# A change to a kernel

A Trainium2 kernel in Tile. Each change is traced through the code before it is run; then its result is given, and at the end why.

## The inputs

The reference program's inputs, by name, type and shape:

~~~text
L0_attn_u: float32 [8, 512, 256]
L0_attn_in_proj_w: float32 [1552, 256]
L0_attn_conv_w: float32 [1024, 1, 4]
L0_attn_conv_b: float32 [1024]
L0_attn_dt_bias: float32 [8]
L0_attn_A_log: float32 [8]
L0_attn_D: float32 [8]
L0_attn_fc_D_w: float32 [8, 512]
L0_attn_norm_w: float32 [512]
L0_attn_out_proj_w: float32 [256, 512]
L0_ffn_Wr: float32 [256, 8]
L0_ffn_br: float32 [8]
L0_ffn_W1: float32 [8, 256, 1024]
L0_ffn_b1: float32 [8, 1024]
L0_ffn_W2: float32 [8, 1024, 256]
L0_ffn_b2: float32 [8, 256]
L1_attn_Wq: float32 [256, 256]
L1_attn_Wk: float32 [256, 256]
L1_attn_Wv: float32 [256, 256]
L1_attn_Wo: float32 [256, 256]
L1_attn_W_down_kv: float32 [256, 64]
L1_attn_W_up_k: float32 [64, 256]
L1_attn_W_up_v: float32 [64, 256]
L1_ffn_router_w: float32 [8, 256]
L1_ffn_router_b: float32 [8]
L1_ffn_experts_inter: float32 [7, 256, 1024]
L1_ffn_experts_out: float32 [7, 1024, 256]
~~~

## The kernel

This version passes the check below. Parts that the changes do not touch are left out, as marked.

~~~python
from contextlib import ExitStack
import concourse.bass as bass
import concourse.tile as tile
from concourse import mybir
from concourse._compat import with_exitstack
from concourse.masks import make_identity
FP = mybir.dt.float32
I32 = mybir.dt.int32
AF = mybir.ActivationFunctionType
ALU = mybir.AluOpType
AX = mybir.AxisListType
PSUM = bass.MemoryType.PSUM
DRAM = bass.MemoryType.DRAM
P = 128
B, S, DM = 8, 512, 256
NT = B * S
NTILE = NT // P
TPB = S // P
KC = DM // P
EPS = 1e-5
DI, NH, HD, DS = 512, 8, 64, 128
HC = DI // P
NXBC = 8
NE, FF = 8, 1024
FC = FF // P
NBLK = (NT + NE * (P - 1)) // P
CAP = NT // NE
NE1 = NE - 1
NSLOT1 = NE1 * CAP
HALF = CAP // 2
# ... lines 31 to 36 left out
def bc(ap, axis, shape):
    return ap.unsqueeze(axis).to_broadcast(shape)
@with_exitstack
def tile_kernel(ctx: ExitStack, tc: tile.TileContext, t, out: bass.AP):
    nc = tc.nc
    V, A, G, T, Y = nc.vector, nc.scalar, nc.gpsimd, nc.tensor, nc.sync
    const = ctx.enter_context(tc.tile_pool(name="const", bufs=1))
    dram = ctx.enter_context(tc.tile_pool(name="dram", bufs=1, space=DRAM))
    def ctile(name, shape, dtype=FP, pool=None):
        return (pool or const).tile(shape, dtype, name=name, tag=name)
    def load(name, shape, pool=None):
        w = ctile("w_" + name, shape, pool=pool)
        Y.dma_start(out=w, in_=t[name])
        return w
# ... lines 51 to 69 left out
    G.iota(iota_b, pattern=[[1, NBLK]], base=0, channel_multiplier=0, allow_small_or_imprecise_dtypes=True)
    zero = ctile("zero", [P, DM])
    G.memset(zero, 0.0)
    xd0 = dram.tile([NBLK * P, DM], FP, name="xd0", tag="xd0")
    yd0 = dram.tile([NBLK * P, DM], FP, name="yd0", tag="yd0")
    xd1 = dram.tile([NSLOT1, DM], FP, name="xd1", tag="xd1")
    yd1 = dram.tile([NSLOT1 + 1, DM], FP, name="yd1", tag="yd1")
    x1 = dram.tile([NT, DM], FP, name="x1", tag="x1")
    xtd = dram.tile([B, P, KC, S], FP, name="xtd", tag="xtd")
    exd = dram.tile([B, 2, NH, S], FP, name="exd", tag="exd")
# ... lines 80 to 92 stand in the diff
            for c in range(TPB):
                st = pool.tile([P, 6], FP, name="st", tag="st", bufs=4)
                V.bn_stats(st, x[:, c, :])
                V.bn_aggr(mv[:, c, :], st)
            ve = pool.tile([P, TPB], FP, name="ve", tag="ve")
            V.tensor_scalar(ve, mv[:, :, 1], EPS, None, ALU.add)
            rs = rsqrt(pool, ve, [P, TPB])
            for c in range(TPB):
                V.tensor_scalar(
                    xn[:, b * TPB + c, :], x[:, c, :], mv[:, c, 0:1], rs[:, c : c + 1], ALU.subtract, ALU.mult
# ... lines 103 to 113 stand in the diff
                        pp[:, c, :], xT[:, k, c * P : (c + 1) * P], w_proj[:, k, :],
                        start=(k == 0), stop=(k == KC - 1),
                    )
            V.tensor_copy(proj[:, b * TPB : (b + 1) * TPB, :], pp)
    def rsqrt(pool, v, shape):
        sq = pool.tile(shape, FP, name="rq_s", tag="rq_s")
        A.activation(sq, v, AF.Sqrt)
        r = pool.tile(shape, FP, name="rq_r", tag="rq_r")
        V.reciprocal(r, sq)
        h = pool.tile(shape, FP, name="rq_h", tag="rq_h")
# ... lines 124 to 129 left out
    def softmax_experts(pool, logits, bias):
# ... lines 131 to 137 left out
        V.reciprocal(m, m)
        V.tensor_tensor(pr, pr, bc(m, 2, E3), ALU.mult)
        return pr
    def first_max(pool, pr, tag):
        m = pool.tile([P, NTILE], FP, name="fm_m" + tag, tag="fm_m" + tag)
        V.tensor_reduce(m, pr, AX.X, ALU.max)
        oh = pool.tile(E3, FP, name="fm_o" + tag, tag="fm_o" + tag)
        V.tensor_tensor(oh, pr, bc(m, 2, E3), ALU.is_equal)
        V.tensor_tensor(oh, oh, bc(iota_e, 1, E3), ALU.mult)
        i = pool.tile([P, NTILE], FP, name="fm_i" + tag, tag="fm_i" + tag)
# ... lines 148 to 158 stand in the diff
        cum = total
        sh = 1
        while sh < NTILE:
            nxt = pool.tile(E3, FP, name="rk_c", tag="rk_c", bufs=2)
            V.tensor_copy(nxt[:, 0:sh, :], cum[:, 0:sh, :])
            V.tensor_tensor(nxt[:, sh:, :], cum[:, sh:, :], cum[:, : NTILE - sh, :], ALU.add)
            cum = nxt
            sh *= 2
        rank = pool.tile(E3, FP, name="rk_r", tag="rk_r")
        V.tensor_tensor(rank, cum, total, ALU.subtract)
        V.tensor_tensor(rank, rank, pre.rearrange("p (t e) -> p t e", e=NE), ALU.add)
        n = pool.tile([P, NE], FP, name="rk_n", tag="rk_n")
        V.tensor_copy(n, cum[:, NTILE - 1, :])
        return rank, n
    def slots_of(pool, oh, where, tag):
        pick = pool.tile(E3, FP, name="so_p", tag="so_p")
        V.tensor_tensor(pick, oh, where, ALU.mult)
        s = pool.tile([P, NTILE], FP, name="so_s" + tag, tag="so_s" + tag)
        V.tensor_reduce(s, pick, AX.X, ALU.add)
# ... lines 178 to 203 stand in the diff
    slot0 = l0c.tile([P, NTILE], I32, name="slot0", tag="slot0")
# ... lines 205 to 236 stand in the diff
        V.tensor_reduce(nb, over, AX.X, ALU.add)
        end = big.tile([P, NE], FP, name="end", tag="end")
        V.tensor_copy(end, nb)
        for e in range(1, NE):
            V.tensor_tensor(end[:, e : e + 1], end[:, e : e + 1], end[:, e - 1 : e], ALU.add)
        first = big.tile([P, NE], FP, name="first", tag="first")
        V.tensor_tensor(first, end, nb, ALU.subtract)
        V.tensor_scalar(first, first, float(P), None, ALU.mult)
        V.tensor_tensor(rank, rank, bc(first, 1, E3), ALU.add)
        V.tensor_copy(slot0, slots_of(big, oh, rank, "a"))
        B3 = [P, NBLK, NE - 1]
        past = big.tile(B3, FP, name="past", tag="past")
        V.tensor_tensor(past, bc(end[:, : NE - 1], 1, B3), bc(iota_b, 2, B3), ALU.is_le)
        be = big.tile([P, NBLK], FP, name="be", tag="be")
        V.tensor_reduce(be, past, AX.X, ALU.add)
        V.tensor_scalar(be, be, float(P), pidx, ALU.mult, ALU.add)
        V.tensor_copy(w_idx, be)
        for i in range(NTILE):
            G.indirect_dma_start(
# ... lines 256 to 319 stand in the diff
                w = e2.tile([P, n], FP, name=name, tag=name, bufs=bufs)
                G.indirect_dma_start(
                    out=w, out_offset=None, in_=t[name], bounds_check=NE * P - 1, oob_is_err=False,
                    in_offset=bass.IndirectOffsetOnAxis(ap=w_idx[:, j : j + 1], axis=0),
                )
                got.append(w)
            return got
        def blocks():
            got = fetch(0)
            for j in range(NBLK):
                xd, w1, w2, b12 = got
# ... lines 331 to 342 stand in the diff
                        f = half * FC // 2 + i
                        for k in range(KC):
                            T.matmul(
                                hp[:, i, :], w1[:, k * FF + f * P : k * FF + (f + 1) * P],
                                xdT[:, k * P : (k + 1) * P], start=(k == 0), stop=(k == KC - 1),
# ... lines 348 to 354 stand in the diff
                    yield
                yp = bank("y_ps", [P, DM], "e")
                for f in range(FC):
                    T.matmul(
                        yp, hT[f // 4][:, f % 4, :], w2[:, f * DM : (f + 1) * DM], start=(f == 0), stop=(f == FC - 1)
# ... lines 360 to 362 left out
                yo = e2.tile([P, DM], FP, name="yo", tag="yo")
                V.tensor_tensor(yo, yp, b12[:, FC:], ALU.add)
                Y.dma_start(out=yd0[j * P : (j + 1) * P, :], in_=yo)
                yield
# ... lines 367 to 375 stand in the diff
                    bounds_check=NBLK * P - 1, oob_is_err=False,
                )
                held.append((i, xi, yg))
                yield
                if i:
                    add(*held.pop(0))
            add(*held.pop(0))
        def add(i, xi, yg):
            V.scalar_tensor_tensor(xi, yg, gate[:, i : i + 1], xi, ALU.mult, ALU.add)
            Y.dma_start(out=x1[i * P : (i + 1) * P, :], in_=xi)
        class Batch:
            def __init__(self, b):
                self.b = b
            def load(self):
                self.xT = p2.tile([P, KC, S], FP, name="xT", tag="xT")
                Y.dma_start(out=self.xT, in_=xtd[self.b])
            def project(self, o):
                pj = bank("pj", [P, S])
                for k in range(KC):
                    T.matmul(
                        pj, w_in[:, k, o * P : (o + 1) * P], self.xT[:, k, :], start=(k == 0), stop=(k == KC - 1)
                    )
                return pj
            def conv(self, q, out_):
# ... lines 400 to 420 stand in the diff
                    T.matmul(fp, fcd[:, k, :], self.x[:, k, :], start=(k == 0), stop=(k == HC - 1))
# ... lines 422 to 433 stand in the diff
                    V.scalar_tensor_tensor(y[:, to], x[:, of], d_rep[:, k : k + 1], y[:, to], ALU.mult, ALU.add)
            def tokens(self, c):
                if c == 0:
                    self.xdt, self.b_tok = {}, {}
                i, cols = self.b * TPB + c, slice(c * P, (c + 1) * P)
                xp = bank("xp", [P, DI])
                for k in range(HC):
                    T.transpose(xp[:, k * P : (k + 1) * P], self.x[:, k, cols], ident)
                for d in range(2):
                    xdt = self.xdt[c, d] = p2.tile([P, DI], FP, name="xdt", tag="xdt", bufs=8)
                    V.tensor_tensor(heads(xdt), heads(xp), bc(dt[:, i, d * NH : (d + 1) * NH], 2, HP), ALU.mult)
                bp = bank("bp", [P, 2, P])
                need = [d for d in range(2) if c != (TPB - 1, 0)[d]]
                for d in need:
                    T.transpose(bp[:, d, :], self.bc[:, 2 * d, cols], ident)
                bt = self.b_tok[c] = p2.tile([P, 2, P], FP, name="b_tok", tag="b_tok", bufs=5)
                A.copy(bt[:, need[0] : need[-1] + 1, :], bp[:, need[0] : need[-1] + 1, :])
            def z_part(self, o):
                if o == 0:
                    self.z = p1.tile([P, HC, S], FP, name="z", tag="z")
# ... lines 454 to 462 stand in the diff
                    V.scalar_tensor_tensor(y, y, 0.5, self.z[:, k, :], ALU.mult, ALU.mult)
                    A.activation(self.z[:, k, :], y, AF.Square)
            def squares(self):
                ps = bank("ss", [P, S])
                for k in range(HC):
                    T.matmul(ps[32 * k : 32 * k + 32, :], ones[:, :32], self.z[:, k, :], start=True, stop=True)
                self.ss = row("ssr")
                A.copy(self.ss, ps)
            def scale(self):
                ps = bank("sm", [P, TPB])
# ... lines 473 to 477 left out
            def output(self, c):
# ... lines 479 to 487 left out
        class Chunk:
# ... lines 489 to 494 left out
            def prepare(self):
                d = self.d
                self.au = p1.tile(H3, FP, name="au", tag="au")
                G.tensor_tensor(
                    self.au, bc(da[:, self.i, d * NH : (d + 1) * NH], 2, H3), bc(MSK[d], 1, H3), ALU.mult
                )
                if not self.first:
                    self.ex = p2.tile([P, HC, P], FP, name="ex", tag="ex", bufs=3)
                    for i in range(2):
                        Y.dma_start(
                            out=self.ex[HD * i : HD * (i + 1), :, :],
                            in_=bc(exd[self.b, d, i::2, self.cols], 0, [HD, HC, P]),
                        )
            def segments(self):
                seg = psum.tile(H3, FP, name="seg", tag="seg", bufs=1)
                for g in range(2):
                    T.matmul(
                        seg[:, g * 4 : (g + 1) * 4, :].rearrange("p h l -> p (h l)"), LOW[self.d],
                        self.au[:, g * 4 : (g + 1) * 4, :].rearrange("p h l -> p (h l)"), start=True, stop=True,
                    )
                self.mt = p2.tile(H3, FP, name="mt", tag="mt")
                A.activation(self.mt, seg, AF.Exp)
            def pairs(self, batch):
                self.bt = batch
                self.cT = batch.bc[:, 1 + 2 * self.d, self.cols]
                cb = bank("cb", [P, P], "s")
                T.matmul(cb, batch.bc[:, 2 * self.d, self.cols], self.cT, start=True, stop=True)
                self.cbm = p2.tile([P, P], FP, name="cbm", tag="cbm")
                V.tensor_tensor(self.cbm, cb, MSK[self.d], ALU.mult)
                self.xdt = batch.xdt[self.c, self.d]
                if not self.last:
                    self.xdd = p2.tile([P, DI], FP, name="xdd", tag="xdd")
                    G.tensor_tensor(
                        heads(self.xdd), heads(self.xdt), bc(dec_tok[:, self.d, self.i, :], 2, HP), ALU.mult
                    )
            def weigh(self):
                V.tensor_tensor(self.mt, self.mt, bc(self.cbm, 1, H3), ALU.mult)
            def inside(self):
# ... lines 533 to 540 left out
                lo = 1 if self.c * P + sh < 0 else 0
                hi = P - 1 if (self.c + 1) * P + sh > S else P
# ... lines 543 to 554 left out
            def behind(self):
                if self.last:
                    return
                sp = bank("sp", [P, DI], "s")
                T.matmul(sp, self.bt.b_tok[self.c][:, self.d, :], self.xdd, start=True, stop=True)
                st = state[self.d]
                if self.first:
                    A.copy(st, sp)
                else:
                    d = self.d
                    G.tensor_tensor(
                        heads(st), heads(st), bc(dec_all[:, self.i, d * NH : (d + 1) * NH], 2, HP), ALU.mult
# ... lines 567 to 576 stand in the diff
                work = []
                def put(of, name, *args):
                    if of:
                        work.append(lambda: getattr(of, name)(*args))
                if j == 0:
                    put(now, "tokens", 1), put(now, "tokens", 2), put(past, "gate")
# ... lines 583 to 589 stand in the diff
                    put(now, "z_part", 1), put(next_, "bc_part", 1), put(now, "z_part", 2)
                elif j == 6:
                    put(next_, "bc_part", 2), put(now, "z_part", 3), put(next_, "bc_part", 3)
                else:
                    if b + 2 < B:
# ... lines 595 to 618 stand in the diff
                    if next(rows, "end") == "end":
                        if batch_done < B - 1:
                            for _ in range(1):
                                if gathered[0] < TPB * batch_done:
                                    next(late, None)
                                    gathered[0] += 1
            gathered = [0]
            for n in range(N):
# ... lines 627 to 645 stand in the diff
                if ahead:
# ... lines 647 to 664 stand in the diff
            last.scale()
            for c in range(TPB):
                last.output(c)
            for _ in rows:
                pass
            for _ in late:
                pass
    l0.close()
    res = ctx.enter_context(tc.tile_pool(name="res", bufs=1))
# ... lines 674 to 676 left out
        Y.dma_start(out=x_sb[:, b * TPB : (b + 1) * TPB, :], in_=rows_of(x1, b))
    l1c = ctx.enter_context(tc.tile_pool(name="l1c", bufs=1))
    w_r = load("w_r", [P, KC, NE], l1c)
# ... lines 680 to 686 left out
    Y.dma_start(out=hv[:DL, :, :AD], in_=t["w_uv"])
# ... lines 688 to 691 left out
    A.activation(band, band, AF.Abs)
    A.activation(band, band, AF.Exp, scale=-DECAY)
    slot1 = [l1c.tile([P, NTILE], I32, name=f"slot1{k}", tag=f"slot1{k}") for k in range(2)]
    wsel = [l1c.tile([P, NTILE], FP, name=f"wsel{k}", tag=f"wsel{k}") for k in range(2)]
    xn = xs.enter_context(tc.tile_pool(name="x1", bufs=1, side="right")).tile(
        [P, NTILE, DM], FP, name="xn1", tag="xn1"
    )
    with tc.tile_pool(name="r1", bufs=2) as pool, tc.tile_pool(name="r1b", bufs=1) as big, tc.tile_pool(
# ... lines 700 to 708 stand in the diff
        rest = big.tile(E3, FP, name="rest", tag="rest")
        V.tensor_scalar(rest, oh1, -2.0, None, ALU.mult)
        V.tensor_tensor(rest, rest, pr, ALU.add)
        m2, oh2 = first_max(big, rest, "b")
        mask = big.tile(E3, FP, name="mask", tag="mask")
        for m, oh in ((m1, oh1), (m2, oh2)):
            pos = big.tile([P, NTILE], FP, name="pos", tag="pos")
# ... lines 716 to 722 stand in the diff
        V.tensor_scalar(valid, rank, float(CAP), None, ALU.is_lt)
        G.memset(valid[:, :, NE1 : NE1 + 1], 0.0)
        base = big.tile([P, NE], FP, name="base", tag="base")
        V.tensor_scalar(base, iota_e, float(CAP), float(NE * CAP - NSLOT1), ALU.mult, ALU.add)
        V.tensor_tensor(rank, rank, bc(base, 1, E3), ALU.add)
        for k, (m, oh) in enumerate(((m1, oh1), (m2, oh2))):
            V.tensor_tensor(oh, oh, valid, ALU.mult)
            sl = slots_of(big, oh, rank, "k")
            V.tensor_scalar(sl, sl, float(NSLOT1), None, ALU.add)
            V.tensor_copy(slot1[k], sl)
            V.tensor_copy(wsel[k], slots_of(big, oh, pr, "w"))
        for i in range(NTILE):
            xi = x_sb[:, i, :]
# ... lines 736 to 741 left out
    with tc.tile_pool(name="a1", bufs=1) as p1, tc.tile_pool(name="a2", bufs=2) as p2, tc.tile_pool(
        name="ap", bufs=1, space=PSUM
    ) as psum, ExitStack() as es:
        def bank(name, shape):
            return psum.tile(shape, FP, name=name, tag="bank", bufs=1)
        w_kv = p1.tile([P, KC, DL], FP, name="w_kv", tag="w_kv")
        w_kt = p2.tile([P, KC, DM], FP, name="w_kt", tag="qT", bufs=6)
        Y.dma_start(out=w_kt, in_=t["w_kt"])
        w_vt = p2.tile([P, KC, DM], FP, name="w_vt", tag="kT", bufs=6)
        Y.dma_start(out=w_vt, in_=t["w_vt"])
        w_dn = p1.tile([P, KC, DL], FP, name="w_dn", tag="w_dn")
        Y.dma_start(out=w_dn, in_=t["w_dn"])
# ... lines 754 to 759 left out
        def expert_rows(e, half):
            at = slice(e * CAP + half * HALF, e * CAP + (half + 1) * HALF)
            xd = e2.tile([P, 2, DM], FP, name="e_xd", tag="e_rows")
# ... lines 763 to 768 left out
        def experts():
            w1, xd = expert_w1(0), expert_rows(0, 0)
            for e in range(NE1):
                w2 = e1.tile([P, FC, DM], FP, name="e_w2", tag="e_w2")
                Y.dma_start(out=w2, in_=t["eo"][e])
                for half in range(2):
                    at = slice(e * CAP + half * HALF, e * CAP + (half + 1) * HALF)
                    xdT = e1.tile([P, KC, HALF], FP, name="e_xdT", tag="e_xdT")
                    tp = bank("e_tp", [P, KC, HALF])
# ... lines 778 to 782 left out
                    hT = e1.tile([P, FC, HALF], FP, name="e_hT", tag="e_hT")
# ... lines 784 to 791 left out
                    if half == 0:
                        xd = expert_rows(e, 1)
                    elif e + 1 < NE1:
                        w1, xd = expert_w1(e + 1), expert_rows(e + 1, 0)
# ... lines 796 to 807 left out
        def project(b, got):
# ... lines 809 to 816 left out
            for n in ("q", "k"):
# ... lines 818 to 831 left out
                rows = dram.tile([DM, S], FP, name=n + "d", tag=n + "d", bufs=2)
# ... lines 833 to 846 left out
        def finish(b, oT):
            for c in range(TPB):
# ... lines 849 to 853 left out
                xi = x_sb[:, b * TPB + c, :]
# ... lines 855 to 862 left out
        def combine():
            held = []
            for i in range(NTILE):
                held.append((i, [e2.tile([P, DM], FP, name="yg1", tag="row1", bufs=4) for _ in range(2)]))
# ... lines 867 to 876 left out
        def add(i, yg):
            xi = x_sb[:, i, :]
# ... lines 879 to 885 left out
        class Step:
# ... lines 887 to 896 left out
                self.p = [p2.tile([P, S], FP, name="s1", tag="s1", bufs=12) for _ in range(4)]
# ... lines 898 to 912 left out
            def transpose(self, pT, heads):
                cc = self.c % 2
                for i in heads:
                    pp = psum.tile([P, TPB, P], FP, name="p_ps", tag="p_ps", bufs=2)
# ... lines 917 to 919 left out
            def values(self, pT, op):
                half = self.c // 2
# ... lines 922 to 929 left out
        def divide(b, g, op, od, rd, held):
# ... lines 931 to 937 left out
            if j == 0:
                held.append(p1.tile([P, KC, S], FP, name="oT", tag="oT"))
# ... lines 940 to 956 left out
            if g == 3:
                urgent.insert(0, finish(b, oT))
        got = []
        for _ in project(0, got):
            pass
        xs.close()
        e1 = es.enter_context(tc.tile_pool(name="f1", bufs=1, side="right"))
# ... lines 964 to 970 stand in the diff
                while queue := half_done or urgent or idle:
                    try:
                        if next(queue[0]):
                            half_done[:] = queue[:1]
                        else:
                            half_done.clear()
                        return True
                    except StopIteration:
                        queue.pop(0)
                return False
            steps = [(b, g, c) for b in range(B) for g in range(4) for c in range(TPB)]
            N = len(steps)
# ... lines 983 to 985 left out
            for n in range(N + 3):
                if n < N:
                    b, g, c = steps[n]
                    if (g, c) == (2, 0) and b + 1 < B:
                        inputs[b + 1] = []
                        urgent.append(project(b + 1, inputs[b + 1]))
# ... lines 992 to 996 left out
                    now.scratch = scratch
                    done.append(now)
                    now.scores()
# ... lines 1000 to 1005 stand in the diff
                if 1 <= n <= N:
                    done[n - 1].exps((0, 1))
                m = n - 2
                if m >= 0 and m % 2 == 0 and m >= 2:
                    s = done[m - 1]
                    if s.c == 1:
                        s_op = psum.tile([P, S], FP, name="o_ps", tag="o_ps", bufs=1)
# ... lines 1013 to 1016 left out
                if 0 <= m < N:
                    if m % 2 == 0:
                        s_pT = [p2.tile([P, TPB, 2 * P], FP, name="pT", tag="pT", bufs=5) for _ in range(4)]
                    done[m].transpose(s_pT, (0, 1))
                if begun:
                    fill()
                if 1 <= n <= N:
                    done[n - 1].exps((2,))
                if 0 <= m < N:
                    done[m].transpose(s_pT, (2, 3))
# ... lines 1027 to 1036 stand in the diff
                        chains.remove(chain)
            for _ in rows:
                pass
def layout(i):
    import numpy as np
    def rows(w):
        return w.reshape(-1, P, w.shape[-1]).transpose(1, 0, 2)
# ... lines 1044 to 1047 left out
    w_in = i["L0_attn_in_proj_w"].T
    n_in = w_in.shape[1] - 2 * NH
    a = {
# ... lines 1051 to 1060 left out
        "dt_bias": every(np.tile(i["L0_attn_dt_bias"], 2)),
        "a_log": every(np.tile(i["L0_attn_A_log"], 2)),
# ... lines 1063 to 1099 left out
~~~

## The check

Each version is built for the chip and then run in the instruction-level simulator with its race detector on. The run must end, and the outputs must be finite and agree with the reference within bounds. A version can fail by a data race, a semaphore race, a deadlock, NaN or inf, wrong values, a read of memory that it has not written, or a refusal by the build. The simulator fills memory that was never written with NaN and refuses most reads of bytes that still belong to an earlier tile. Tile gives a tile its slot at its first write; tiles of one tag take their slots in the order in which the code first writes them, while other ready work may be reordered; a deadlock over slots is found when the kernel is built.

## Change 1, to the kernel above

~~~diff
--- before.py
+++ after.py
@@ -80,13 +80,12 @@
     fdd = dram.tile([B, NH, S], FP, name="fdd", tag="fdd")
     def rows_of(src, b):
         return src[b * S : (b + 1) * S, :].rearrange("(c p) d -> p c d", p=P)
-    def clear(dst, rows):
+    def clear(dst, rows, lo, hi):
         n = rows // P
-        A.dma_start(out=dst.rearrange("(p r) d -> p r d", p=P), in_=bc(zero, 1, [P, n, DM]))
-    clear(xd0, NBLK * P)
-    clear(xd1, NSLOT1)
-    A.dma_start(out=yd1[NSLOT1 : NSLOT1 + 1, :], in_=zero[0:1, :])
-    def norm_and_project(x_of, xn, xT_of, w_proj, n_proj, proj, pool, psum):
+        A.dma_start(
+            out=dst[: n * P, :].rearrange("(p r) d -> p r d", p=P)[:, lo:hi, :], in_=bc(zero, 1, [P, hi - lo, DM])
+        )
+    def norm_and_project(x_of, xn, xT_of, w_proj, n_proj, proj, pool, bank):
         for b in range(B):
             x = x_of(b)
             mv = pool.tile([P, TPB, 2], FP, name="mv", tag="mv")
@@ -103,11 +102,11 @@
                 )
             xT = xT_of(b)
             for k in range(KC):
-                tp = psum.tile([P, S], FP, name="tp", tag="tp", bufs=3)
+                tp = bank("tp", [P, S], 0)
                 for c in range(TPB):
                     T.transpose(tp[:, c * P : (c + 1) * P], xn[:, b * TPB + c, k * P : (k + 1) * P], ident)
                 A.copy(xT[:, k, :], tp)
-            pp = psum.tile([P, TPB, n_proj], FP, name="pp", tag="pp", bufs=2)
+            pp = bank("pp", [P, TPB, n_proj], 1)
             for c in range(TPB):
                 for k in range(KC):
                     T.matmul(
@@ -148,11 +147,11 @@
         V.tensor_reduce(i, oh, AX.X, ALU.min)
         V.tensor_tensor(oh, bc(i, 2, E3), bc(iota_e, 1, E3), ALU.is_equal)
         return m, oh
-    def ranks(pool, psum, mask):
+    def ranks(pool, bank, mask):
         flat = mask.rearrange("p t e -> p (t e)")
-        pre = psum.tile([P, NTILE * NE], FP, name="pre", tag="pp", bufs=2)
+        pre = bank("pre", [P, NTILE * NE], 1)
         T.matmul(pre, row_lt, flat, start=True, stop=True)
-        tot = psum.tile([P, NTILE * NE], FP, name="tot", tag="pp", bufs=2)
+        tot = bank("tot", [P, NTILE * NE], 1)
         T.matmul(tot, ones, flat, start=True, stop=True)
         total = pool.tile(E3, FP, name="rk_t", tag="rk_t")
         V.tensor_copy(total, tot.rearrange("p (t e) -> p t e", e=NE))
@@ -178,26 +177,41 @@
         return s
     l0 = ctx.enter_context(ExitStack())
     l0c = l0.enter_context(tc.tile_pool(name="l0c", bufs=1))
-    w_in = load("w_in", [P, KC, 2 * P * HC + NXBC * P - DI], l0c)
+    m1 = l0.enter_context(tc.tile_pool(name="m1", bufs=1))
+    m2 = l0.enter_context(tc.tile_pool(name="m2", bufs=2))
+    mp = l0.enter_context(tc.tile_pool(name="mp", bufs=1, space=PSUM))
+    xs = ctx.enter_context(ExitStack())
+    xn = xs.enter_context(tc.tile_pool(name="x0", bufs=1, side="right")).tile(
+        [P, NTILE, DM], FP, name="xn0", tag="xn0"
+    )
+    r0 = ExitStack()
+    r0p = r0.enter_context(tc.tile_pool(name="r0", bufs=2))
+    r0b = r0.enter_context(tc.tile_pool(name="r0b", bufs=1))
+    us = {}
+    def ask(b):
+        us[b] = m1.tile([P, TPB, DM], FP, name="u", tag="u", bufs=2)
+        Y.dma_start(out=us[b], in_=rows_of(t["u"], b))
+    ask(0)
     w_small = load("w_small", [P, KC, 2 * NH + NE], l0c)
-    w_out = load("w_out", [P, HC, DM], l0c)
-    norm_w = load("norm_w", [P, HC], l0c)
+    ask(1)
+    dt_bias = load("dt_bias", [P, 2 * NH], l0c)
+    a_log = load("a_log", [P, 2 * NH], l0c)
+    br = load("br", [P, NE], l0c)
     conv_w = load("conv_w", [P, NXBC, 4], l0c)
     conv_b = load("conv_b", [P, NXBC], l0c)
     d_rep = load("d_rep", [P, HC], l0c)
     d_col = load("d_col", [NH, 1], l0c)
     fcd = load("fcd", [P, HC, NH], l0c)
-    dt_bias = load("dt_bias", [P, 2 * NH], l0c)
-    a_log = load("a_log", [P, 2 * NH], l0c)
-    br = load("br", [P, NE], l0c)
-    for k in range(HC):
-        V.tensor_scalar(w_out[:, k, :], w_out[:, k, :], norm_w[:, k : k + 1], None, ALU.mult)
+    norm_w = load("norm_w", [P, HC], l0c)
+    w_in = ctile("w_in", [P, KC, 2 * P * HC + NXBC * P - DI], pool=l0c)
+    w_out = ctile("w_out", [P, HC, DM], pool=l0c)
     V.tensor_scalar(conv_w, conv_w, 0.5, None, ALU.mult)
     V.tensor_scalar(conv_b, conv_b, 0.5, None, ALU.mult)
     share = ctile("share", [P, 1], pool=l0c)
     G.memset(share, 1.0 / (32 * DI))
     LOW, MSK = (row_gt, row_lt), (row_le, row_ge)
     D3 = [P, NTILE, 2 * NH]
+    f2 = "p t e -> p (t e)"
     dt = l0c.tile(D3, FP, name="dt", tag="dt")
     da = l0c.tile(D3, FP, name="da", tag="da")
     gate = l0c.tile([P, NTILE], FP, name="gate", tag="gate")
@@ -205,32 +219,57 @@
     w_idx = l0c.tile([P, NBLK], I32, name="w_idx", tag="w_idx")
     dec_tok = l0c.tile([P, 2, NTILE, NH], FP, name="dec_tok", tag="dec_tok")
     dec_all = l0c.tile(D3, FP, name="dec_all", tag="dec_all")
-    xs = ctx.enter_context(ExitStack())
-    xn = xs.enter_context(tc.tile_pool(name="x0", bufs=1, side="right")).tile(
-        [P, NTILE, DM], FP, name="xn0", tag="xn0"
-    )
-    with tc.tile_pool(name="r0", bufs=2) as pool, tc.tile_pool(name="r0b", bufs=1) as big, tc.tile_pool(
-        name="r0p", bufs=2, space=PSUM
-    ) as psum:
+    def bank(name, shape, tag="gen"):
+        return mp.tile(shape, FP, name=name, tag=("e", "s")[tag] if isinstance(tag, int) else tag, bufs=2)
+    def row(name):
+        return m2.tile([P, S], FP, name=name, tag="row", bufs=8)
+    def route():
+        pool, big = r0p, r0b
         proj = big.tile([P, NTILE, 2 * NH + NE], FP, name="proj0", tag="proj0")
+        xTs = {}
         def keep(b):
             Y.dma_start(out=xtd[b], in_=xTs[b])
         def x_of(b):
             if b:
                 keep(b - 1)
-            x = pool.tile([P, TPB, DM], FP, name="u", tag="u", bufs=3)
-            Y.dma_start(out=x, in_=rows_of(t["u"], b))
-            return x
-        xTs = {}
+            if b >= 2:
+                ask(b)
+            n = NBLK // B + 1
+            clear(xd0, NBLK * P, b * n, min(NBLK, (b + 1) * n))
+            if b == 3:
+                Y.dma_start(out=w_in, in_=t["w_in"])
+            if b == 5:
+                Y.dma_start(out=w_out, in_=t["w_out"])
+            return us[b]
         def xT_of(b):
-            xTs[b] = pool.tile([P, KC, S], FP, name="xT", tag="xT", bufs=3)
+            xTs[b] = m2.tile([P, KC, S], FP, name="xT", tag="xT")
             return xTs[b]
-        norm_and_project(x_of, xn, xT_of, w_small, 2 * NH + NE, proj, pool, psum)
+        norm_and_project(x_of, xn, xT_of, w_small, 2 * NH + NE, proj, pool, bank)
         keep(B - 1)
+        v, u, z, z2 = (row(n).rearrange("p (t e) -> p t e", e=2 * NH) for n in ("sp_v", "sp_u", "sp_z", "sp_z2"))
+        V.tensor_tensor(v, proj[:, :, : 2 * NH], bc(dt_bias, 1, D3), ALU.add)
+        A.activation(u, v, AF.Abs)
+        A.activation(u, u, AF.Exp, scale=-1.0)
+        V.tensor_scalar(z, u, 2.0, None, ALU.add)
+        V.reciprocal(z, z)
+        V.tensor_tensor(z, z, u, ALU.mult)
+        V.tensor_tensor(z2, z, z, ALU.mult)
+        acc = u
+        V.tensor_scalar(acc, z2, 1.0 / 17.0, 1.0 / 15.0, ALU.mult, ALU.add)
+        for k in range(13, 0, -2):
+            V.tensor_tensor(acc, acc, z2, ALU.mult)
+            V.tensor_scalar(acc, acc, 1.0 / k, None, ALU.add)
+        V.tensor_tensor(acc, acc, z, ALU.mult)
+        V.tensor_scalar(acc, acc, 2.0, None, ALU.mult)
+        V.scalar_tensor_tensor(dt.rearrange(f2), v.rearrange(f2), 0.0, acc.rearrange(f2), ALU.max, ALU.add)
+        ea = big.tile([P, 2 * NH], FP, name="ea", tag="ea")
+        A.activation(ea, a_log, AF.Exp)
+        V.tensor_scalar(ea, ea, -1.0, None, ALU.mult)
+        V.tensor_tensor(da, dt, bc(ea, 1, D3), ALU.mult)
         pr = softmax_experts(big, proj[:, :, 2 * NH :], br)
         m, oh = first_max(big, pr, "a")
         V.tensor_copy(gate, m)
-        rank, n = ranks(big, psum, oh)
+        rank, n = ranks(big, bank, oh)
         over = big.tile([P, NE, NTILE], FP, name="over", tag="over")
         V.tensor_tensor(over, bc(n, 2, [P, NE, NTILE]), bc(iota_t, 1, [P, NE, NTILE]), ALU.is_gt)
         nb = big.tile([P, NE], FP, name="nb", tag="nb")
@@ -256,64 +295,40 @@
                 out=xd0, out_offset=bass.IndirectOffsetOnAxis(ap=slot0[:, i : i + 1], axis=0),
                 in_=xn[:, i, :], in_offset=None, bounds_check=NBLK * P - 1, oob_is_err=False,
             )
-        v = big.tile(D3, FP, name="sp_v", tag="sp_v")
-        V.tensor_tensor(v, proj[:, :, : 2 * NH], bc(dt_bias, 1, D3), ALU.add)
-        u = big.tile(D3, FP, name="sp_u", tag="sp_u")
-        A.activation(u, v, AF.Abs)
-        A.activation(u, u, AF.Exp, scale=-1.0)
-        z = big.tile(D3, FP, name="sp_z", tag="sp_z")
-        V.tensor_scalar(z, u, 2.0, None, ALU.add)
-        V.reciprocal(z, z)
-        V.tensor_tensor(z, z, u, ALU.mult)
-        z2 = big.tile(D3, FP, name="sp_z2", tag="sp_z2")
-        V.tensor_tensor(z2, z, z, ALU.mult)
-        acc = u
-        V.tensor_scalar(acc, z2, 1.0 / 17.0, 1.0 / 15.0, ALU.mult, ALU.add)
-        f2 = "p t e -> p (t e)"
-        for k in range(13, 0, -2):
-            V.tensor_tensor(acc, acc, z2, ALU.mult)
-            V.tensor_scalar(acc, acc, 1.0 / k, None, ALU.add)
-        V.tensor_tensor(acc, acc, z, ALU.mult)
-        V.tensor_scalar(acc, acc, 2.0, None, ALU.mult)
-        V.scalar_tensor_tensor(dt.rearrange(f2), v.rearrange(f2), 0.0, acc.rearrange(f2), ALU.max, ALU.add)
-        ea = big.tile([P, 2 * NH], FP, name="ea", tag="ea")
-        A.activation(ea, a_log, AF.Exp)
-        V.tensor_scalar(ea, ea, -1.0, None, ALU.mult)
-        V.tensor_tensor(da, dt, bc(ea, 1, D3), ALU.mult)
-        dp = psum.tile([P, 2, NTILE * NH], FP, name="dp", tag="tp", bufs=3)
+    def decays():
+        dp = bank("dp", [P, 2, NTILE * NH], 0)
         for d in range(2):
             T.matmul(
                 dp[:, d, :].rearrange("p (t h) -> p t h", h=NH), LOW[d], da[:, :, d * NH : (d + 1) * NH],
                 start=True, stop=True,
             )
         A.activation(dec_tok.rearrange("p d t h -> p d (t h)"), dp, AF.Exp)
-        ta = psum.tile([P, NTILE * 2 * NH], FP, name="ta", tag="tp", bufs=3)
+        ta = bank("ta", [P, NTILE * 2 * NH], 0)
         T.matmul(ta, ones, da.rearrange(f2), start=True, stop=True)
         A.activation(dec_all.rearrange(f2), ta, AF.Exp)
+    def edges():
         for b in range(B):
             for d in range(2):
-                ct = psum.tile([NH, S], FP, name="ct", tag="tp", bufs=3)
+                ct = bank("ct", [NH, S], 0)
                 for c in range(TPB):
                     T.matmul(
                         ct[:, c * P : (c + 1) * P], da[:, b * TPB + c, d * NH : (d + 1) * NH], MSK[d],
                         start=True, stop=True,
                     )
-                e8 = pool.tile([NH, S], FP, name="e8", tag="e8", bufs=3)
-                A.activation(e8, ct, AF.Exp)
-                Y.dma_start(out=exd[b, d], in_=e8)
-    with tc.tile_pool(name="m1", bufs=1) as p1, tc.tile_pool(name="m2", bufs=2) as p2, tc.tile_pool(
-        name="mp", bufs=1, space=PSUM
-    ) as psum, ExitStack() as es:
+                e8 = row("e8")
+                A.activation(e8[:NH, :], ct, AF.Exp)
+                Y.dma_start(out=exd[b, d], in_=e8[:NH, :])
+    route()
+    for k in range(HC):
+        V.tensor_scalar(w_out[:, k, :], w_out[:, k, :], norm_w[:, k : k + 1], None, ALU.mult)
+    with ExitStack() as es:
+        p1, p2, psum = m1, m2, mp
         H3 = [P, NH, P]
         HP = [P, NH, HD]
-        def bank(name, shape, tag="gen"):
-            return psum.tile(shape, FP, name=name, tag=tag, bufs=2)
         def heads(ap):
             return ap.rearrange("p (h e) -> p h e", e=HD)
-        def row(name):
-            return p2.tile([P, S], FP, name=name, tag="row", bufs=6)
         def fetch(j):
-            xd = e2.tile([P, DM], FP, name="xd", tag="xd")
+            xd = e2.tile([P, DM], FP, name="xd", tag="xd", bufs=3)
             Y.dma_start(out=xd, in_=xd0[j * P : (j + 1) * P, :])
             got = [xd]
             for name, n, bufs in (("w1", KC * FF, 2), ("w2", FC * DM, 2), ("b12", FC + DM, 2)):
@@ -331,12 +346,12 @@
                 tp = bank("xdT_ps", [P, DM], "e")
                 for k in range(KC):
                     T.transpose(tp[:, k * P : (k + 1) * P], xd[:, k * P : (k + 1) * P], ident)
-                xdT = e2.tile([P, DM], FP, name="xdT", tag="xdT")
+                xdT = e2.tile([P, DM], FP, name="xdT", tag="xdT", bufs=3)
                 A.copy(xdT, tp)
                 if j + 1 < NBLK:
                     got = fetch(j + 1)
                 yield
-                hT = [e2.tile([P, FC // 2, P], FP, name="hT", tag="hT", bufs=3) for _ in range(2)]
+                hT = [e2.tile([P, FC // 2, P], FP, name="hT", tag="hT", bufs=2) for _ in range(2)]
                 for half in range(2):
                     hp = bank("h_ps", [P, FC // 2, P], "e")
                     for i in range(FC // 2):
@@ -348,7 +363,7 @@
                             )
                     for i in range(FC // 2):
                         f = half * FC // 2 + i
-                        if i % 2:
+                        if half == 0:
                             A.activation(hT[half][:, i, :], hp[:, i, :], AF.Relu, bias=b12[:, f : f + 1])
                         else:
                             V.tensor_scalar(hT[half][:, i, :], hp[:, i, :], b12[:, f : f + 1], 0.0, ALU.add, ALU.max)
@@ -367,9 +382,9 @@
         def gather():
             held = []
             for i in range(NTILE):
-                xi = e2.tile([P, DM], FP, name="xi", tag="xi", bufs=3)
+                xi = e2.tile([P, DM], FP, name="xi", tag="xd", bufs=3)
                 Y.dma_start(out=xi, in_=x1[i * P : (i + 1) * P, :])
-                yg = e2.tile([P, DM], FP, name="yg", tag="yg", bufs=3)
+                yg = e2.tile([P, DM], FP, name="yg", tag="xdT", bufs=3)
                 G.indirect_dma_start(
                     out=yg, out_offset=None, in_=yd0,
                     in_offset=bass.IndirectOffsetOnAxis(ap=slot0[:, i : i + 1], axis=0),
@@ -400,21 +415,23 @@
                 pj = self.project(HC + q)
                 cv = row("cv")
                 A.activation(cv, pj, AF.Identity, bias=conv_b[:, q : q + 1], scale=conv_w[:, q, 3:4])
-                for s in range(1, 4):
-                    V.scalar_tensor_tensor(
-                        cv[:, s:], pj[:, : S - s], conv_w[:, q, 3 - s : 4 - s], cv[:, s:], ALU.mult, ALU.add
-                    )
-                th = row("th")
-                A.activation(th, cv, AF.Tanh)
-                V.scalar_tensor_tensor(out_, th, 1.0, cv, ALU.add, ALU.mult)
+                def taps():
+                    for s in range(1, 4):
+                        V.scalar_tensor_tensor(
+                            cv[:, s:], pj[:, : S - s], conv_w[:, q, 3 - s : 4 - s], cv[:, s:], ALU.mult, ALU.add
+                        )
+                    th = row("th")
+                    A.activation(th, cv, AF.Tanh)
+                    return lambda: V.scalar_tensor_tensor(out_, th, 1.0, cv, ALU.add, ALU.mult)
+                return taps
             def x_part(self, q):
                 if q == 0:
                     self.x = p1.tile([P, HC, S], FP, name="x", tag="x")
-                self.conv(q, self.x[:, q, :])
+                return self.conv(q, self.x[:, q, :])
             def bc_part(self, q):
                 if q == 0:
                     self.bc = p2.tile([P, NXBC - HC, S], FP, name="bc", tag="bc")
-                self.conv(HC + q, self.bc[:, q, :])
+                return self.conv(HC + q, self.bc[:, q, :])
             def skip(self):
                 fp = bank("fp", [NH, S])
                 for k in range(HC):
@@ -422,12 +439,18 @@
                 fd = row("fd")
                 A.activation(fd[:NH, :], fp, AF.Identity, bias=d_col)
                 Y.dma_start(out=fdd[self.b], in_=fd[:NH, :])
+            def ask(self, k):
+                if k == 0:
+                    self.fr = {}
+                self.fr[k] = p2.tile([P, S], FP, name="fr", tag="fr")
+                for i in range(2):
+                    Y.dma_start(
+                        out=self.fr[k][HD * i : HD * (i + 1), :], in_=bc(fdd[self.b, 2 * k + i, :], 0, [HD, S])
+                    )
             def start(self, k):
                 if k == 0:
                     self.yT = p2.tile([P, HC, S], FP, name="yT", tag="yT")
-                fr = row("fr")
-                for i in range(2):
-                    Y.dma_start(out=fr[HD * i : HD * (i + 1), :], in_=bc(fdd[self.b, 2 * k + i, :], 0, [HD, S]))
+                fr = self.fr[k]
                 y, x = self.yT[:, k, :], self.x[:, k, :]
                 V.tensor_tensor(y, x, fr, ALU.mult)
                 for to, of in ((slice(1, S), slice(0, S - 1)), (slice(0, S - 1), slice(1, S))):
@@ -454,9 +477,9 @@
                 pj = self.project(o)
                 th = row("tz")
                 A.activation(th, pj, AF.Tanh, scale=0.5)
-                V.scalar_tensor_tensor(self.z[:, o, :], th, 1.0, pj, ALU.add, ALU.mult)
+                return lambda: V.scalar_tensor_tensor(self.z[:, o, :], th, 1.0, pj, ALU.add, ALU.mult)
             def gate(self):
-                self.u = p1.tile([P, TPB, DM], FP, name="u", tag="u")
+                self.u = p1.tile([P, TPB, DM], FP, name="u", tag="u", bufs=2)
                 Y.dma_start(out=self.u, in_=rows_of(t["u"], self.b))
                 for k in range(HC):
                     y = self.yT[:, k, :]
@@ -567,10 +590,42 @@
                     )
                     V.tensor_tensor(st, st, sp, ALU.add)
         state = [p1.tile([P, DI], FP, name=f"st{d}", tag=f"st{d}") for d in range(2)]
+        batch = {b: Batch(b) for b in range(B)}
+        chunk = [Chunk(n) for n in range(2 * TPB * B)]
+        N = len(chunk)
+        pending = []
+        def slot(work=None):
+            new = work() if work else None
+            pending[:] = [more for more in [p() for p in pending] if callable(more)]
+            if callable(new):
+                pending.append(new)
+        first = batch[0]
+        first.load()
+        for q in range(4):
+            slot(lambda: first.x_part(q))
+        slot(), slot()
+        first.skip()
+        first.ask(0), first.ask(1)
+        for q in range(4):
+            slot(lambda: first.bc_part(q))
+            if q < 2:
+                first.start(q)
+                first.ask(q + 2)
+        slot(), slot()
+        first.start(2), first.start(3)
+        first.tokens(0), first.tokens(3)
+        decays()
+        chunk[0].prepare()
+        chunk[0].segments()
+        chunk[1].prepare()
+        chunk[0].pairs(first)
+        chunk[0].weigh()
+        edges()
+        batch[1].load()
+        r0.close()
+        xs.close()
+        e2 = es.enter_context(tc.tile_pool(name="e2", bufs=2, side="right"))
         with tc.manual_schedule(engines=ENGINES):
-            batch = {b: Batch(b) for b in range(B)}
-            chunk = [Chunk(n) for n in range(2 * TPB * B)]
-            N = len(chunk)
             def others(n):
                 b, j = n // 8, n % 8
                 now, past, next_ = batch[b], batch.get(b - 1), batch.get(b + 1)
@@ -583,7 +638,7 @@
                 elif j == 1:
                     put(past, "squares"), put(next_, "x_part", 0), put(past, "scale"), put(next_, "x_part", 1)
                 elif j in (2, 3):
-                    put(past, "output", 2 * j - 4), put(next_, "x_part", j), put(past, "output", 2 * j - 3)
+                    put(next_, "x_part", j), put(past, "output", 2 * j - 4), put(past, "output", 2 * j - 3)
                 elif j == 4:
                     put(next_, "skip"), put(now, "z_part", 0), put(next_, "bc_part", 0)
                 elif j == 5:
@@ -595,24 +650,6 @@
                         batch[b + 2].load()
                     put(next_, "tokens", 0), put(next_, "tokens", 3)
                 return work
-            batch[0].load()
-            batch[1].load()
-            for q in range(4):
-                batch[0].x_part(q)
-            batch[0].skip()
-            for q in range(4):
-                batch[0].bc_part(q)
-            chunk[0].prepare()
-            for k in range(HC):
-                batch[0].start(k)
-            batch[0].tokens(0)
-            batch[0].tokens(3)
-            chunk[0].segments()
-            chunk[1].prepare()
-            chunk[0].pairs(batch[0])
-            chunk[0].weigh()
-            xs.close()
-            e2 = es.enter_context(tc.tile_pool(name="e2", bufs=2, side="right"))
             rows, late = blocks(), gather()
             def fill(n):
                 for _ in range(n):
@@ -627,19 +664,20 @@
                 batch_done = n // 8 - (n % 8 < 4)
                 work = others(n)
                 now = chunk[n]
+                next_ = batch.get(n // 8 + 1)
                 ahead = chunk[n + 1] if n + 1 < N else None
-                begun = n >= 3
+                begun = n >= 2
+                def turn():
+                    slot(work.pop(0) if work else None)
                 if ahead:
                     ahead.segments()
                 if n + 2 < N:
                     chunk[n + 2].prepare()
-                if work:
-                    work.pop(0)()
+                turn()
                 if begun:
                     fill(1)
                 now.inside()
-                if work:
-                    work.pop(0)()
+                turn()
                 if begun:
                     fill(1)
                 now.before()
@@ -647,18 +685,23 @@
                     ahead.pairs(batch[ahead.b])
                 if begun:
                     fill(1)
-                if work:
-                    work.pop(0)()
+                turn()
                 now.behind()
                 if ahead:
                     ahead.weigh()
                 if begun:
                     fill(1)
-                for w in work:
-                    w()
-                if n % 8 >= 5 and n // 8 + 1 < B:
-                    for k in ((0,), (1,), (2, 3))[n % 8 - 5]:
-                        batch[n // 8 + 1].start(k)
+                while work:
+                    turn()
+                if n // 8 + 1 < B:
+                    what = {4: "a0 a1", 5: "s0 a2", 6: "s1 a3 s2", 7: "s3"}.get(n % 8, "")
+                    for w in what.split():
+                        (next_.ask if w[0] == "a" else next_.start)(int(w[1]))
+                if n % 8 == 3 and n // 8 < NE1:
+                    e = n // 8
+                    clear(xd1, NSLOT1, TPB * e, TPB * (e + 1))
+                    if e == 0:
+                        A.dma_start(out=yd1[NSLOT1 : NSLOT1 + 1, :], in_=zero[0:1, :])
             last = batch[B - 1]
             last.gate()
             last.squares()
@@ -700,9 +743,11 @@
         name="r1p", bufs=2, space=PSUM
     ) as psum:
         proj = big.tile([P, NTILE, NE], FP, name="proj1", tag="proj1")
+        def bank(name, shape, tag):
+            return psum.tile(shape, FP, name=name, tag=("tp", "pp")[tag], bufs=3 - tag)
         norm_and_project(
             lambda b: x_sb[:, b * TPB : (b + 1) * TPB, :], xn, lambda b: xnT[:, :, b * S : (b + 1) * S],
-            w_r, NE, proj, pool, psum,
+            w_r, NE, proj, pool, bank,
         )
         pr = softmax_experts(big, proj, rb)
         m1, oh1 = first_max(big, pr, "a")
@@ -716,7 +761,7 @@
             V.tensor_scalar(pos, m, 0.0, None, ALU.is_gt)
             V.tensor_tensor(oh, oh, bc(pos, 2, E3), ALU.mult)
         V.tensor_tensor(mask, oh1, oh2, ALU.add)
-        rank, _ = ranks(big, psum, mask)
+        rank, _ = ranks(big, bank, mask)
         noop = big.tile([P, NTILE], FP, name="noop", tag="noop")
         V.tensor_tensor(noop, pr[:, :, NE1], mask[:, :, NE1], ALU.mult)
         valid = big.tile(E3, FP, name="valid", tag="valid")
@@ -964,7 +1009,7 @@
         e2 = es.enter_context(tc.tile_pool(name="f2", bufs=2, side="right"))
         with tc.manual_schedule(engines=ENGINES):
             finished, combined = set(), set()
-            urgent, idle, chains = [], [experts()], []
+            urgent, idle, chains = [], [], []
             rows = combine()
             half_done = []
             def fill():
@@ -1000,6 +1045,8 @@
                 for chain in list(chains):
                     if next(chain, "end") == "end":
                         chains.remove(chain)
+                if n == 20:
+                    idle.append(experts())
                 begun = n >= 6
                 if begun:
                     fill()
@@ -1027,10 +1074,9 @@
                 if 1 <= n <= N:
                     done[n - 1].exps((3,))
                 if begun:
-                    if not fill():
-                        next(rows, None)
-                    if n % 2 and not fill():
-                        next(rows, None)
+                    for _ in range(2):
+                        if not fill() and n > 20:
+                            next(rows, None)
             while fill() or chains:
                 for chain in list(chains):
                     if next(chain, "end") == "end":
~~~

### Trace

1. Hunks in order.
- `clear` takes a range `lo:hi`; the first clears of `xd0`, `xd1` and the `yd1` zero row go.
- `tp`, `pp`, `pre`, `tot` come from `bank`: tag 0 is "e", tag 1 is "s", `bufs=2`, pool `mp`.
- `m1`, `m2`, `mp`, `x0`, `r0`, `r0b` open early; `ask(b)` loads tag "u"; `w_in`, `w_out` load at b = 3, 5.
- `route()`: `xd0` cleared in pieces, `xT` in `m2`, softplus tiles on tag "row" (6 to 8 buffers).
- `decays()`, `edges()` split off; `e8` on "row".
- `xd`, `xdT` get 3 buffers, shared with `xi`, `yg`; `hT` gets 2; the Relu is split by `half`.
- `conv`, `z_part` return deferred closures; `fr` gets its own tag.
- Prologue moves out of `manual_schedule`; `others` reordered for j = 2, 3.
- Main loop: `turn()`, an ask/start table, `xd1` clears.
- Layer 1: local `bank`, `experts()` joins at n = 20.

2. Do the clears cover the tensors? NBLK = (4096 + 1016) // 128 = 39, so n = 39 // 8 + 1 = 5. Ranges are 0:5, 5:10, up to 35:39 at b = 7, which is all 39 rows per partition, all before the scatter. NSLOT1 = 7 × 512 = 3584, 28 rows per partition; e = 0..6 clear 4e:4e+4, ending at 28. The `yd1` row is written at n = 3.

3. PSUM space: `mp` holds "gen" 2 banks, "e" 2, "s" 2, and `seg` [128, 8, 128] fp32 at 4096 bytes, 2 banks: 8 in all. `tp`, `dp`, `ta`, `ct` are 2048 bytes each; `pre` 1024; `pp` 4 × 24 × 4 = 384. No tag grows past a bank. `pre` and `tot` are both live on "s", two of two. Layer 1: `bufs=3 - tag` gives 3 and 2, as before.

4. SBUF in the routing phase: `m1` and `m2` now stand beside `xn` (32 × 256 × 4 = 32 KiB) and `r0`, `r0b`. Growth of `m1` and `m2`: "row" +4096, "fr" +4096, "u" +4096 bytes. Savings in `e2`: `xd` +1024, `xdT` +1024, `xi` −3072, `yg` −3072, `hT` −2048, net −6144. The constants and several tiles are in lines left out, so no total can be formed; a refusal for space stays possible.

5. Tags "u" and "xT". `ask(2)` writes after the readers of `us[0]`, which stand earlier in the code. `keep(b - 1)` is issued in `x_of(b)`, so `xTs[b - 2]` has all readers before `xT_of(b)`. `first.load()` follows `keep(B - 1)`; `batch[1].load()` takes the second slot. Both cycles free in code order.

6. Writers before readers in the prologue: `w_in` is loaded at b = 3, before `first.x_part(0)`; `w_out` at b = 5, before its scaling after `route()`. `dt` is written in `route()` before `tokens`. `decays()` writes `dec_tok` before `chunk[0].pairs`. `prepare` reads `exd` only `if not self.first`; chunks 0 and 1 are prepared before `edges()`, and `Chunk.__init__` is left out. `tokens(0)`, `tokens(3)` show the two chunks that open each direction.

7. `slot` runs the new work, then the pending closures; `taps` runs one turn later, the final multiply two turns later. Prologue: four `x_part` slots, then `slot(), slot()` finish q = 3 before `first.skip()`, and again before `tokens`. "gen" holds `pj` q until `taps` q, issued in the slot of q + 1: two live of two.

8. Is "gen" overdrawn in the main loop? j = 1: `squares`, `x_part 0`, `scale`, `x_part 1`; `taps` 0 runs in the turn of `scale`, before `pj` 1 is written. j = 2: `x_part 2` (then `taps` 1), `output 0` (then `taps` 2), `output 1` (final 2). The body of `output` is left out; with one "gen" tile it takes the slot `pj` 1 freed. j = 4: `skip`, `z_part 0`, `bc_part 0`; `fp` is freed at once, the z closure runs in turn 3. j = 5 to 6 alternate with two live.

9. Does `skip` at j = 4 read unfinished `x`? At j = 3, `x_part 3` is turn 1, `taps` turn 2, final turn 3. The reordering in `others` finishes `x[:, 3, :]` in time.

10. `bc`: at j = 6, `bc_part 3` is turn 3; `taps` runs at j = 7 turn 1, the final at turn 2. `tokens(0)` of `next_` needs d = 1, so `bc[:, 2]`, final at j = 6 turn 3. `tokens(3)` needs `bc[:, 0]`. `ahead.pairs` at j = 7 reads `bc[:, 1 + 2 * d]` after turn 2, so even `bc[:, 3]` is written. For b = 6, 7 the `load` entry is absent and `tokens` moves up a turn, with the same channels. For b = 7 the `z_part 3` closure runs in a later empty `turn()` before `last.gate()`.

11. `self.z` has one buffer in `p1`; its first write is at j = 4, after `squares` of the past batch at j = 1. `self.x` of the next batch is first written at j = 2 turn 1 or j = 1; the old `x` was last read by `tokens` at j = 0 in the printed lines.

12. "fr" has 2 buffers: a0 a1, s0 a2, s1 a3 s2, s3; each ask follows the start that frees a slot, and a0 follows `skip`. "row": each `cv` lives three turns, `th` two, far under 8.

13. `e2`: `hT` with 2 buffers is written after the previous block's `yp` matmuls in code. `gather` advances only once `rows` has ended, and holds at most two `xi` and two `yg` of three. Each `hp` bank is now read by one engine. `blocks` begins at n = 2, after the scatter in code order.

14. Pool order: `r0.close()` releases `r0b`, `r0` above `m2`; `xs` is on the right side and closes before `e2` opens there. All `xn` readers are in `route()`.

15. Layer 1: could `combine` run before the experts? `next(rows, None)` needs `n > 20` and a false `fill()`; from n = 20 `idle` holds `experts()` until it ends, so `fill()` stays true. The closing `while fill()` drains the rest. The bodies of `combine` and `project` are left out.

16. No fault was found in the printed lines. The riskiest new access is `pairs` reading `batch.bc[:, 1 + 2 * self.d, self.cols]` at j = 7, closed in turns before `ahead.pairs`. Remaining risks, in order: SBUF space in the routing phase, then a slot deadlock on "gen" through the unprinted `output`. The forecast is a pass.

Verdict before the run: it passes the check (chance of passing: 66 in 100).

### Result

The version passed the check. It also gave the right result on a Trainium2 chip.

## Why change 1 passed

A near version read memory that it had not written, or went out of bounds:

~~~text
RuntimeError: Attempt to read data for sbuf tensor dec_tok_150 (id: 38) accessed memory that's uninitialized
~~~

From that version to this one:

~~~diff
--- before.py
+++ after.py
@@ -307,4 +307,5 @@
         T.matmul(ta, ones, da.rearrange(f2), start=True, stop=True)
         A.activation(dec_all.rearrange(f2), ta, AF.Exp)
+    def edges():
         for b in range(B):
             for d in range(2):
@@ -614,4 +615,5 @@
         first.start(2), first.start(3)
         first.tokens(0), first.tokens(3)
+        decays()
         chunk[0].prepare()
         chunk[0].segments()
@@ -619,5 +621,5 @@
         chunk[0].pairs(first)
         chunk[0].weigh()
-        decays()
+        edges()
         batch[1].load()
         r0.close()
~~~

The easiest place to break was the order of the new prologue. `pairs` reads `dec_tok` on GpSimd under `if not self.last`: `bc(dec_tok[:, self.d, self.i, :], 2, HP)`. The only printed writer of `dec_tok` is `A.activation(dec_tok.rearrange("p d t h -> p d (t h)"), dp, AF.Exp)`, which the change moved out of the routing block into `decays()`.

The rule comes from the code and the message: dependencies follow the order in which accesses are traced, so a read traced before the first write has no writer to wait for, and the simulator refuses most such reads, this one included. The near version called `decays()` after `chunk[0].weigh()`, hence after `chunk[0].pairs(first)`. The message names `dec_tok_150` as uninitialized; it does not name the instruction, but `decays()` moved across only five calls (`prepare` twice, `segments`, `pairs`, `weigh`), all printed, and only `pairs` reads `dec_tok`. On a chip it would likely have scaled `xdd` by stale bytes (not run).

The passing version calls `decays()` before `chunk[0].prepare()`. Only the `exd` loop, split off as `edges()`, stays late. `prepare` reads `exd` only under `if not self.first`, and chunks 0 and 1 are prepared before `edges()`; that both are first chunks rests on the left-out `Chunk.__init__` and on the pass.

The trace in hindsight. Step 6 decided it: "`decays()` writes `dec_tok` before `chunk[0].pairs`". Step 16 named the `bc` read at j = 7 as riskiest, while the near version broke at `dec_tok`.

Step 10 is false in two places. It swaps the directions: `need` gives d = 0 for `tokens(0)`, so `bc[:, 0]`, and d = 1 for `tokens(3)`, so `bc[:, 2]`. It also treats `load` as an entry of `work`, but `batch[b + 2].load()` is called directly, so `tokens` never moves up a turn, and for b = 7 `next_` is absent and no `tokens` runs at j = 7. Its conclusion holds, since both channels are finished by j = 6 turn 3.

Step 11 stands: no reader of the old `x` after `tokens` at j = 0 is printed. Its "j = 2 turn 1 or j = 1" resolves to j = 1, where `x_part` 0 runs and its final multiply follows two turns later.

Steps 4, 6, 8 and 15 rested on left-out lines. The pass settles SBUF space, the "gen" slots in `output`, and the early `prepare` calls.

To carry over. When a block is wrapped in a function and its call is moved, list each tile it writes and confirm that the call is traced before the first reader of each, including readers inside methods called in a prologue.
